# A change to a kernel

A Trainium2 kernel in Tile for eight cores. Each change is traced through the code before it is run; then its result is given, and at the end why.

## The inputs

From the reference program:

~~~python
kernel_name = 'mk_seq_postln_d1_jaxref_r8_1f2560'
_drawn_inputs = setup_float32
def setup_float32(seed: int=0):
    np.random.seed(seed)
    _w = jnp.asarray
    def _L0_attn_setup():
        import jax, jax.numpy as jnp
        import numpy as np
        import math
        NUM_HEADS = 16
        key = jax.random.key(0)
        ks = jax.random.split(key, 5)
        B, S, D = (2, 256, 256)
        scale = 1.0 / math.sqrt(D)
        return {'x': jax.random.normal(ks[0], (B, S, D), dtype=jnp.float32), 'Wq': jax.random.normal(ks[1], (D, D), dtype=jnp.float32) * scale, 'Wk': jax.random.normal(ks[2], (D, D), dtype=jnp.float32) * scale, 'Wv': jax.random.normal(ks[3], (D, D), dtype=jnp.float32) * scale, 'Wp': jax.random.normal(ks[4], (D, D), dtype=jnp.float32) * scale}
    _L0_attn_in = _L0_attn_setup()
    def _L0_ffn_setup():
        import jax, jax.numpy as jnp
        import numpy as np
        H, I, E, K = (256, 96, 8, 2)
        NUM_LOADED = 8
        key = jax.random.key(0)
        ks = jax.random.split(key, 5)
        scale = 0.02
        return {'hidden_states': jax.random.normal(ks[0], (2, 128, H), dtype=jnp.float32), 'router_w': jax.random.normal(ks[1], (E, H), dtype=jnp.float32) * scale, 'gate_w': jax.random.normal(ks[2], (E, I, H), dtype=jnp.float32) * scale, 'up_w': jax.random.normal(ks[3], (E, I, H), dtype=jnp.float32) * scale, 'down_w': jax.random.normal(ks[4], (E, H, I), dtype=jnp.float32) * scale}
    _L0_ffn_in = _L0_ffn_setup()
    _d = {'L0_attn_x': _L0_attn_in['x'], 'L0_attn_Wq': _L0_attn_in['Wq'], 'L0_attn_Wk': _L0_attn_in['Wk'], 'L0_attn_Wv': _L0_attn_in['Wv'], 'L0_attn_Wp': _L0_attn_in['Wp'], 'L0_ffn_router_w': _L0_ffn_in['router_w'], 'L0_ffn_gate_w': _L0_ffn_in['gate_w'], 'L0_ffn_up_w': _L0_ffn_in['up_w'], 'L0_ffn_down_w': _L0_ffn_in['down_w']}
    _x0 = _d['L0_attn_x']
    _d['L0_attn_x'] = jax.random.normal(jax.random.fold_in(jax.random.key(0), 1), (2, 512, 256), dtype=_x0.dtype)
    del _x0
    return _d
def setup_float32(seed=0):
    import zlib
    import numpy as np
    out = dict(_drawn_inputs(seed))
    spreads = {}
    factors = {'L0_ffn_router_w': 8.0,
     'L0_ffn_gate_w': 7.777,
     'L0_ffn_up_w': 7.713,
     'L0_ffn_down_w': 7.692}
    for name, (base, spread) in spreads.items():
        noise = np.random.default_rng([zlib.crc32(name.encode()), seed]).standard_normal(out[name].shape)
        drawn = base * np.exp(spread * noise) if base else spread * noise
        out[name] = jnp.asarray(drawn.astype(out[name].dtype))
    for name, factor in factors.items():
        out[name] = (out[name] * factor).astype(out[name].dtype)
    return out
def setup_inputs():
    return {k: jnp.asarray(v).astype(jnp.bfloat16) for k, v in setup_float32(0).items()}
~~~

## The kernel

This version passes the check below. Lines that stand in the diff are not repeated here, as marked.

~~~python
import concourse.bass as bass
import concourse.tile as tile
from concourse import mybir
from concourse.libnrt import (
    PhysicalAddress,
    get_dma_mask_from_physical,
    logical_to_physical_core_id,
)
# ... lines 9 to 38 stand in the diff
                base = arm.logical - rank
                node = arm.node_id_4
                def addr(r):
                    return PhysicalAddress.from_phys(
                        logical_to_physical_core_id(base + r, node), node_id=node
                    )
                dst = addr(0)
                if rank != 0:
                    m = get_dma_mask_from_physical(arm.pa.phys, dst.phys)
                    cc.remote_dma(
                        every[:, rank, :],
                        y[:],
                        remote_sem=recv,
                        pid=dst.pnc,
                        routing_id=dst.rid,
                        dma_engine_mask=m,
                    )
                else:
                    cc.wait_entry_barrier(synchronizes=[every[:]])
                    n = sum(
                        get_dma_mask_from_physical(addr(r).phys, dst.phys).bit_count()
                        for r in range(1, 8)
                    )
                    cc.wait_inc(recv, n, acquire=[every[:]])
        o0 = out[0, :, :].rearrange("(i j) d -> i j d", j=4)
        o1 = out[1, :, :].rearrange("(i j) d -> i j d", j=4)
# ... lines 65 to 357 stand in the diff
~~~

## The check

Each version is built for the chip and then run in the instruction-level simulator with its race detector on. The run must end, and the outputs must be finite and agree with the reference within bounds. A version can fail by a data race, a semaphore race, a deadlock, NaN or inf, wrong values, a read of memory that it has not written, or a refusal by the build. The simulator fills memory that was never written with NaN and refuses most reads of bytes that still belong to an earlier tile. Tile gives a tile its slot at its first write; tiles of one tag take their slots in the order in which the code first writes them, while other ready work may be reordered; a deadlock over slots is found when the kernel is built. The race detector takes semaphore waits and drains, with what follows from them, as order. Queue order serves between TensorE's matmuls and transposes, except in the row-tile case below; on another engine it does not order a compute instruction's write after an earlier compute instruction's read, whatever the distance. It also counts as data races, when nothing orders them, two engines on one PSUM bank and 32-partition quadrant, reads included; two matmuls from different row tiles of one tiling mode into one bank and quadrant; and two Pool instructions in which different Q7 cores both read or both write the same 16 partitions, the cores being counted from each operand's start partition. A wait on an engine's compute instruction covers its earlier compute instructions. Most reads of SBUF or PSUM bytes last written under another tensor's name are refused, padding included.

## Change 1, to the kernel above

~~~diff
--- before.py
+++ after.py
@@ -9,30 +9,32 @@
 BF = mybir.dt.bfloat16
 HF = mybir.dt.float16
 F32 = mybir.dt.float32
+I32 = mybir.dt.int32
+U32 = mybir.dt.uint32
 ALU = mybir.AluOpType
 ACTF = mybir.ActivationFunctionType
+AX = mybir.AxisListType
 EPS = 1e-5
+NEG = -1e30
+SE = (256 * EPS) ** 0.5
+ZLO, ZHI = 1e-30, 1e30
+WARM = 44
 def input_shard_spec():
     return {"L0_attn_x": ("core_a", None, None)}
 def kernel(tc, ins, outs):
     nc = tc.nc
     out = outs[0]
-    x = ins["L0_attn_x"]
-    wq, wk, wv, wp = (ins["L0_attn_W" + c] for c in "qkvp")
-    rw = ins["L0_ffn_router_w"]
-    gw, uw, dw = ins["L0_ffn_gate_w"], ins["L0_ffn_up_w"], ins["L0_ffn_down_w"]
     group = [list(range(8))]
     with (
         tc.sbuf_pool(name="c", bufs=1) as cp,
-        tc.psum_pool(name="ps", bufs=5) as pS,
+        tc.psum_pool(name="ps", bufs=4) as pS,
         tc.psum_pool(name="pt", bufs=2) as pT,
         tc.psum_pool(name="po", bufs=1) as pO,
     ):
         every = cp.tile([128, 8, 256], BF, name="every")
         y = cp.tile([128, 256], BF, name="y")
-        nc.gpsimd.memset(every[:].bitcast(mybir.dt.uint32), 0)
         with tc.collective(replica_groups=group, shared_outs=[every[:]], sems=1) as cc:
-            _body(nc, tc, cp, pS, pT, pO, x, wq, wk, wv, wp, rw, gw, uw, dw, y)
+            Layer(tc, cp, pS, pT, pO, ins, y).run()
             (recv,) = cc.sems
             for arm in tc.SwitchCoreId([mybir.EngineType.Pool]):
                 rank = arm.logical % 8
@@ -65,293 +67,442 @@
         nc.sync.dma_start(out=o0[:, 0, :], in_=y[:])
         nc.scalar.dma_start(out=o1, in_=every[:, 4:8, :])
         nc.sync.dma_start(out=o0[:, 1:4, :], in_=every[:, 1:4, :])
-def _body(nc, tc, cp, pS, pT, pO, x, wq, wk, wv, wp, rw, gw, uw, dw, y):
-    V, A, G, T, SP = nc.vector, nc.scalar, nc.gpsimd, nc.tensor, nc.sync
-    def sb(shape, dt, name):
-        return cp.tile(shape, dt, name=name)
-    xs = sb([128, 4, 256], BF, "xs")
-    SP.dma_start(out=xs[:], in_=x[0, :, :].rearrange("(p j) d -> p j d", j=4))
-    wn = {}
-    for k, w, e in (("k", wk, A), ("q", wq, SP), ("v", wv, A), ("p", wp, SP)):
-        wn[k] = sb([128, 2, 256], BF, "w" + k)
-        e.dma_start(out=wn[k][:], in_=w[:, :].rearrange("(b p) d -> p b d", p=128))
-    gn = sb([128, 6, 256], BF, "gn")
-    un = sb([128, 6, 256], BF, "un")
-    dn = sb([128, 2, 768], BF, "dn")
-    rn = sb([8, 256], BF, "rn")
-    SP.dma_start(
-        out=gn[:], in_=gw[:, :, :].rearrange("e i d -> (e i) d").rearrange("(t p) d -> p t d", p=128)
-    )
-    SP.dma_start(
-        out=un[:], in_=uw[:, :, :].rearrange("e i d -> (e i) d").rearrange("(t p) d -> p t d", p=128)
-    )
-    for hb in range(2):
-        G.dma_start(
-            out=dn[:, hb, :].rearrange("p (e i) -> p e i", e=8),
-            in_=dw[:, hb * 128 : hb * 128 + 128, :].rearrange("e p i -> p e i"),
+class Layer:
+    def __init__(self, tc, cp, pS, pT, pO, ins, y):
+        self.tc, self.nc = tc, tc.nc
+        self.cp, self.pS, self.pT, self.pO = cp, pS, pT, pO
+        self.ins, self.y = ins, y
+    def sb(self, shape, dt, name):
+        return self.cp.tile(shape, dt, name=name)
+    def s_bank(self, name, shape=(128, 512), dt=F32):
+        return self.pS.tile(list(shape), dt, name=name, tag="s")
+    def t_bank(self, name, shape=(128, 1024), dt=BF):
+        return self.pT.tile(list(shape), dt, name=name, tag="t")
+    def run(self):
+        self.load()
+        self.constants()
+        self.project()
+        self.early()
+        self.attention()
+        self.weights()
+        w2, r2, rz = self.rest(self.O, "m")
+        bad = self.check(rz)
+        nc = self.nc
+        flag = nc.values_load(
+            bad[0:1, 0:1],
+            engines=[
+                mybir.EngineType.PE,
+                mybir.EngineType.Activation,
+                mybir.EngineType.DVE,
+                mybir.EngineType.Pool,
+            ],
+            min_val=0,
+            max_val=1,
         )
-    G.dma_start(out=rn[:], in_=rw[:, :])
-    id32 = sb([128, 128], F32, "id32")
-    G.memset(id32[:], 0.0)
-    G.affine_select(
-        out=id32[:], in_=id32[:], compare_op=ALU.not_equal, fill=1.0, base=0,
-        pattern=[[-1, 128]], channel_multiplier=1,
-    )
-    idb = sb([128, 128], BF, "idb")
-    V.tensor_copy(idb[:], id32[:])
-    idh = sb([128, 128], HF, "idh")
-    V.tensor_copy(idh[:], id32[:])
-    cen = sb([128, 2, 256], BF, "cen")
-    G.memset(cen[:], -1.0 / 256)
-    for a in range(2):
-        V.tensor_scalar(
-            out=cen[:, a, a * 128 : a * 128 + 128], in0=id32[:], scalar1=-1.0 / 256, scalar2=None, op0=ALU.add
+        with self.tc.If(flag > 0, preferred_fallthrough_block=False):
+            O = self.attention_true_max()
+            w2b, r2b, _ = self.rest(O, "f")
+            nc.vector.tensor_copy(w2[:], w2b[:])
+            nc.vector.tensor_copy(r2[:], r2b[:])
+        nc.vector.tensor_scalar(out=self.y[:], in0=w2[:, 0:256], scalar1=r2[:], scalar2=None, op0=ALU.mult)
+    def load(self):
+        nc, sb, ins = self.nc, self.sb, self.ins
+        V, A, G, SP = nc.vector, nc.scalar, nc.gpsimd, nc.sync
+        x = ins["L0_attn_x"][0, :, :].rearrange("(p j) d -> p j d", j=4)
+        self.xs = [sb([128, 2, 256], BF, f"xs{i}") for i in range(2)]
+        SP.dma_start(out=self.xs[0][:], in_=x[:, 0:2, :])
+        A.dma_start(out=self.xs[1][:], in_=x[:, 2:4, :])
+        self.wn = {}
+        for k, e in (("k", SP), ("q", A), ("v", SP), ("p", SP)):
+            self.wn[k] = sb([128, 2, 256], BF, "w" + k)
+            e.dma_start(out=self.wn[k][:], in_=ins["L0_attn_W" + k][:, :].rearrange("(b p) d -> p b d", p=128))
+        self.gn = sb([128, 6, 256], BF, "gn")
+        self.un = sb([128, 6, 256], BF, "un")
+        self.dn = sb([128, 2, 768], BF, "dn")
+        self.rn = sb([8, 256], BF, "rn")
+        for t, k in ((self.gn, "gate"), (self.un, "up")):
+            SP.dma_start(
+                out=t[:],
+                in_=ins[f"L0_ffn_{k}_w"][:, :, :].rearrange("e i d -> (e i) d").rearrange("(t p) d -> p t d", p=128),
+            )
+    def constants(self):
+        nc, sb = self.nc, self.sb
+        V, A, G = nc.vector, nc.scalar, nc.gpsimd
+        idb = self.idb = sb([128, 128], BF, "idb")
+        G.memset(idb[:].bitcast(U32), 0)
+        G.affine_select(
+            out=idb[:], in_=idb[:], compare_op=ALU.not_equal, fill=1.0, base=0,
+            pattern=[[-1, 128]], channel_multiplier=1,
         )
-    M0 = sb([128, 32, 4], F32, "M0")
-    G.memset(M0[:], 1.0)
-    for jj in range(4):
-        sl = M0[32 * jj : 32 * jj + 32].rearrange("p a b -> p (a b)")
-        G.affine_select(
-            out=sl, in_=sl, compare_op=ALU.is_ge, fill=0.0, base=-jj, pattern=[[1, 128]], channel_multiplier=-4
+        G.dma_start(out=self.rn[:], in_=self.ins["L0_ffn_router_w"][:, :])
+        nm0 = sb([128, 32, 4], F32, "nm0")
+        G.memset(nm0[:], 0.0)
+        for jj in range(4):
+            sl = nm0[32 * jj : 32 * jj + 32].rearrange("p a b -> p (a b)")
+            G.affine_select(
+                out=sl, in_=sl, compare_op=ALU.is_ge, fill=NEG, base=-jj, pattern=[[1, 128]], channel_multiplier=-4
+            )
+        dw = self.ins["L0_ffn_down_w"]
+        for hb in range(2):
+            G.dma_start(
+                out=self.dn[:, hb, :].rearrange("p (e i) -> p e i", e=8),
+                in_=dw[:, hb * 128 : hb * 128 + 128, :].rearrange("e p i -> p e i"),
+            )
+        self.Vs = sb([128, 4, 16, 17], HF, "Vs")
+        G.memset(self.Vs[:, :, :, 16:17], 1.0)
+        self.PT = []
+        for kt in range(4):
+            self.PT.append(sb([128, 16, 128], BF, f"PT{kt}"))
+            if kt:
+                G.memset(self.PT[kt][:].bitcast(U32)[:, :, 0 : 16 * kt], 0)
+        self.one = sb([128, 1], F32, "one")
+        G.memset(self.one[:], 1.0)
+        self.ones = sb([1, 128], F32, "ones")
+        G.memset(self.ones[:], 1.0)
+        self.se = sb([1, 1], F32, "se")
+        G.memset(self.se[:], SE)
+        self.mh = sb([128, 1], F32, "mh")
+        G.memset(self.mh[:], -0.5)
+        idh = self.idh = sb([128, 128], HF, "idh")
+        V.tensor_copy(idh[:], idb[:])
+        cen = self.cen = sb([128, 2, 256], BF, "cen")
+        V.memset(cen[:], -1.0 / 256)
+        for a in range(2):
+            V.tensor_scalar(
+                out=cen[:, a, a * 128 : a * 128 + 128], in0=idb[:], scalar1=-1.0 / 256, scalar2=None, op0=ALU.add
+            )
+        pm = self.pm = sb([128, 2], F32, "pm")
+        V.reduce_sum(out=pm[:], in_=idb[:].rearrange("p (a r e) -> p r a e", r=2, e=16), axis=AX.XY)
+        self.jv = nc.vector.partition_id() % 4
+        nm = self.nm = sb([128, 32], BF, "nm")
+        V.tensor_copy(nm[:].unsqueeze(2), nm0[:, :, bass.ds(self.jv, 1)])
+        ab = self.ab = sb([128, 1], F32, "ab")
+    def project(self):
+        nc, sb, idb = self.nc, self.sb, self.idb
+        V, A, G, T = nc.vector, nc.scalar, nc.gpsimd, nc.tensor
+        self.O = [self.pO.tile([128, 512], F32, name=f"O{c}", tag=f"o{c}") for c in range(2)]
+        with self.tc.high_priority(offset=-100000):
+            for i in range(WARM):
+                T.matmul(self.O[1][:, 256:384], idb[:], idb[:], start=True, stop=True, skip_group_check=True)
+        xp = [self.t_bank(f"xp{c}", (128, 4, 128)) for c in range(2)]
+        for j in range(4):
+            for c in range(2):
+                T.transpose(xp[c][:, j, :], self.xs[j // 2][:, j % 2, c * 128 : c * 128 + 128], idb[:])
+        xT = [sb([128, 4, 4, 32], BF, f"xT{c}") for c in range(2)]
+        xq = self.xq = [sb([128, 4, 32], BF, f"xq{c}") for c in range(2)]
+        for c in range(2):
+            (A.copy if c else V.tensor_copy)(
+                xT[c][:].rearrange("p k j q -> p j k q"), xp[c][:].rearrange("p j (k q) -> p j k q", k=4)
+            )
+        for c in range(2):
+            V.tensor_copy(xq[c][:].unsqueeze(2), xT[c][:, :, bass.ds(self.jv, 1), :])
+        xTf = [t[:].rearrange("p k j q -> p (k j q)") for t in xT]
+        xqf = self.xqf = [t[:].rearrange("p k q -> p (k q)") for t in xq]
+        def wtrans(k, eng):
+            ps = self.s_bank("w" + k, (128, 2, 256), BF)
+            for db in range(2):
+                for eb in range(2):
+                    T.transpose(
+                        ps[:, db, eb * 128 : eb * 128 + 128], self.wn[k][:, eb, db * 128 : db * 128 + 128], idb[:]
+                    )
+            t = sb([128, 2, 256], BF, f"W{k}T")
+            eng(t[:], ps[:])
+            return t
+        WkT = wtrans("k", V.tensor_copy)
+        WqT = wtrans("q", A.copy)
+        K0, K1 = self.K0, self.K1 = sb([128, 2, 128], HF, "K0"), sb([128, 2, 384], HF, "K1")
+        ps = self.s_bank("k0", (128, 2, 128))
+        for c in range(2):
+            for db in range(2):
+                T.matmul(ps[:, c, :], WkT[:, db, c * 128 : c * 128 + 128], xTf[db][:, 0:128], start=db == 0, stop=db == 1)
+        A.copy(K0[:], ps[:])
+        Qb = self.Qb = sb([128, 2, 2, 128], HF, "Qb")
+        for par in range(2):
+            ps = self.s_bank(f"q{par}", (128, 2, 128))
+            for c in range(2):
+                for db in range(2):
+                    T.matmul(ps[:, c, :], WqT[:, db, c * 128 : c * 128 + 128], xqf[db], start=db == 0, stop=db == 1)
+            if par:
+                A.mul(Qb[:, :, par, :], ps[:], self.pm[:, par : par + 1])
+            else:
+                V.tensor_scalar(
+                    out=Qb[:, :, par, :], in0=ps[:], scalar1=self.pm[:, par : par + 1], scalar2=None, op0=ALU.mult
+                )
+        for c in range(2):
+            ps = self.t_bank(f"k1{c}", (128, 384), F32)
+            for db in range(2):
+                T.matmul(ps[:], WkT[:, db, c * 128 : c * 128 + 128], xTf[db][:, 128:512], start=db == 0, stop=db == 1)
+            V.tensor_copy(K1[:, c, :], ps[:])
+        WvT = wtrans("v", V.tensor_copy)
+        for k2 in range(2):
+            ps = self.t_bank(f"v{k2}", (128, 512), F32)
+            for kk in range(2):
+                kt = 2 * k2 + kk
+                for db in range(2):
+                    T.matmul(
+                        ps[:, kk * 256 : kk * 256 + 256], xTf[db][:, kt * 128 : kt * 128 + 128], WvT[:, db, :],
+                        start=db == 0, stop=db == 1,
+                    )
+            V.tensor_copy(
+                self.Vs[:, 2 * k2 : 2 * k2 + 2, :, 0:16].rearrange("p k h e -> p (k h) e"),
+                ps[:].rearrange("p (k e) -> p k e", e=16),
+            )
+    def early(self):
+        pass
+    def scores(self, out, s, c, kt, qs, **kw):
+        rows = slice(32 * s, 32 * s + 32)
+        k = self.K0[rows, c, :] if kt == 0 else self.K1[rows, c, kt * 128 - 128 : kt * 128]
+        self.nc.tensor.matmul(out, k, self.Qb[rows, c, :, qs], **kw)
+    def attention(self):
+        nc = self.nc
+        V, A, G, T = nc.vector, nc.scalar, nc.gpsimd, nc.tensor
+        PT, Vs, O = self.PT, self.Vs, self.O
+        first = [True, True]
+        def unit(c, hf, kts):
+            ps = self.s_bank(f"s{c}{hf}{kts[0]}")
+            off = 0
+            views = []
+            st = True
+            for kt in kts:
+                nq = 128 - 32 * kt
+                v = ps[:, off : off + 4 * nq].rearrange("p (s r q) -> p s r q", s=2, r=2)
+                for s in range(2):
+                    self.scores(
+                        v[:, s], 2 * hf + s, c, kt, slice(32 * kt, 128), start=st, stop=False, skip_group_check=True
+                    )
+                    st = False
+                views.append((kt, nq, v))
+                off += 4 * nq
+            for kt, nq, v in views:
+                T.matmul(
+                    v[:, :, :, 0:32].rearrange("p s r q -> p (s r) q"), self.idb[:],
+                    self.nm[:].unsqueeze(1).broadcast_to([128, 4, 32]), start=False, stop=True, skip_group_check=True,
+                )
+            for kt, nq, v in views:
+                h0 = 8 * c + 4 * hf
+                A.activation(
+                    PT[kt][:, h0 : h0 + 4, 32 * kt : 128], v.rearrange("p s r q -> p (s r) q"), ACTF.Exp, scale=0.25
+                )
+            for kt, nq, v in views:
+                for h in range(8 * c + 4 * hf, 8 * c + 4 * hf + 4):
+                    g = h % 8
+                    T.matmul(
+                        O[c][:, 17 * g : 17 * g + 17], PT[kt][:, h, :], Vs[:, kt, h, :], start=first[c], stop=kt == 3,
+                        skip_group_check=True,
+                    )
+                    first[c] = False
+        for c in range(2):
+            for kts in ((0,), (1,), (2, 3)):
+                for hf in range(2):
+                    unit(c, hf, kts)
+        A.activation(self.ab[:], self.one[:], ACTF.Silu)
+    def weights(self):
+        nc, sb, idb, cen = self.nc, self.sb, self.idb, self.cen
+        V, A, G, T = nc.vector, nc.scalar, nc.gpsimd, nc.tensor
+        wp = self.wn["p"]
+        rt = self.t_bank("rt", (128, 2, 8))
+        for db in range(2):
+            T.transpose(rt[:, db, :], self.rn[:, db * 128 : db * 128 + 128], idb[0:8, 0:8])
+        rT = sb([128, 2, 8], BF, "rT")
+        V.tensor_copy(rT[:], rt[:])
+        rp = self.t_bank("rp", (128, 2, 8), F32)
+        for db in range(2):
+            for a in range(2):
+                T.matmul(rp[:, db, :], cen[:, a, db * 128 : db * 128 + 128], rT[:, a, :], start=a == 0, stop=a == 1)
+        RT = self.RT = [sb([128, 2, 8], BF, f"RT{i}") for i in range(2)]
+        V.tensor_copy(RT[0][:], rp[:])
+        V.tensor_tensor(out=RT[1][:], in0=rp[:], in1=RT[0][:], op=ALU.subtract)
+        pr = self.t_bank("pr", (128, 2, 8), F32)
+        for db in range(2):
+            n = 0
+            for a in range(2):
+                for i in range(2):
+                    T.matmul(
+                        pr[:, db, :], wp[:, a, db * 128 : db * 128 + 128], RT[i][:, a, :], start=n == 0, stop=n == 3
+                    )
+                    n += 1
+        PR = self.PR = [sb([128, 2, 8], HF, f"PR{i}") for i in range(2)]
+        V.tensor_copy(PR[0][:], pr[:])
+        V.tensor_tensor(out=PR[1][:], in0=pr[:], in1=PR[0][:], op=ALU.subtract)
+        WpT = self.WpT = sb([128, 2, 256], HF, "WpT")
+        ps = self.t_bank("wpc", (128, 512), F32)
+        for db in range(2):
+            for a in range(2):
+                T.matmul(
+                    ps[:, db * 256 : db * 256 + 256], wp[:, a, db * 128 : db * 128 + 128], cen[:, a, :],
+                    start=a == 0, stop=a == 1,
+                )
+        V.tensor_copy(WpT[:].rearrange("p d e -> p (d e)"), ps[:])
+        gT = self.gT = sb([128, 2, 768], BF, "gT")
+        uT = self.uT = sb([128, 2, 768], BF, "uT")
+        for nat, dst in ((self.gn, gT), (self.un, uT)):
+            for db in range(2):
+                w = self.t_bank("gu")
+                for t in range(6):
+                    T.transpose(w[:, t * 128 : t * 128 + 128], nat[:, t, db * 128 : db * 128 + 128], idb[:])
+                V.tensor_copy(dst[:, db, :], w[:, 0:768])
+        dT = self.dT = sb([128, 6, 256], BF, "dT")
+        for j2 in range(3):
+            ps = self.t_bank("dps", (128, 512), F32)
+            for jj in range(2):
+                j = 2 * j2 + jj
+                for hb in range(2):
+                    T.matmul(
+                        ps[:, jj * 256 : jj * 256 + 256], self.dn[:, hb, j * 128 : j * 128 + 128], cen[:, hb, :],
+                        start=hb == 0, stop=hb == 1,
+                    )
+            A.copy(dT[:, 2 * j2 : 2 * j2 + 2, :].rearrange("p j d -> p (j d)"), ps[:])
+    def rest(self, O, p):
+        nc, idb, cen, xqf = self.nc, self.idb, self.cen, self.xqf
+        sb = lambda shape, dt, name: self.sb(shape, dt, p + name)
+        V, A, G, T = nc.vector, nc.scalar, nc.gpsimd, nc.tensor
+        WpT, RT, PR = self.WpT, self.RT, self.PR
+        rz = sb([128, 16, 1], F32, "rz")
+        on = [sb([128, 8, 16], HF, f"on{c}") for c in range(2)]
+        oT = [sb([128, 128], HF, f"oT{c}") for c in range(2)]
+        for c in range(2):
+            Ov = O[c][:, 0:136].rearrange("p (h e) -> p h e", e=17)
+            V.reciprocal(rz[:, 8 * c : 8 * c + 8], Ov[:, :, 16:17])
+            V.tensor_tensor(
+                out=on[c][:], in0=Ov[:, :, 0:16], in1=rz[:, 8 * c : 8 * c + 8].broadcast_to([128, 8, 16]), op=ALU.mult
+            )
+            ops = self.t_bank(f"{p}ops{c}", (128, 128), HF)
+            T.transpose(ops[:], on[c][:].rearrange("p h e -> p (h e)"), self.idh[:])
+            V.tensor_copy(oT[c][:], ops[:])
+        zt = [self.s_bank(f"{p}zt{b}", (128, 128)) for b in range(2)]
+        ap = self.s_bank(p + "ap", (128, 257))
+        L = self.t_bank(p + "L", (128, 8), F32)
+        for b in range(2):
+            for a in range(2):
+                T.matmul(zt[b][:], cen[:, a, b * 128 : b * 128 + 128], xqf[a], start=a == 0, stop=False)
+        for a in range(2):
+            T.matmul(ap[:, 0:256], xqf[a], cen[:, a, :], start=a == 0, stop=False, skip_group_check=True)
+        T.matmul(ap[:, 256:257], self.ones[:], self.se[:], start=False, stop=False, skip_group_check=True)
+        for a in range(2):
+            for i in range(2):
+                T.matmul(L[:], xqf[a], RT[i][:, a, :], start=a + i == 0, stop=False)
+        for c in range(2):
+            for b in range(2):
+                T.matmul(zt[b][:], WpT[:, c, b * 128 : b * 128 + 128], oT[c][:], start=False, stop=c == 1)
+            T.matmul(ap[:, 0:256], oT[c][:], WpT[:, c, :], start=False, stop=c == 1, skip_group_check=True)
+            for i in range(2):
+                T.matmul(L[:], oT[c][:], PR[i][:, c, :], start=False, stop=c + i == 2)
+        zT = [sb([128, 128], BF, f"zT{b}") for b in range(2)]
+        V.tensor_copy(zT[0][:], zt[0][:])
+        A.copy(zT[1][:], zt[1][:])
+        junk = sb([128, 257], F32, "junk")
+        var = sb([128, 1], F32, "var")
+        A.activation(junk[:], ap[:], ACTF.Square, scale=1.0 / 16, accum_out=var[:])
+        r = sb([128, 1], F32, "r")
+        G.tensor_tensor(out=r[:], in0=var[:], in1=self.mh[:], op=ALU.pow)
+        m8 = sb([128, 8], F32, "m8")
+        V.max(out=m8[:], in_=L[:])
+        nb = sb([128, 1], F32, "nb")
+        V.tensor_scalar(out=nb[:], in0=m8[:, 0:1], scalar1=m8[:, 1:2], scalar2=-0.5, op0=ALU.add, op1=ALU.mult)
+        dL = sb([128, 8], F32, "dL")
+        V.tensor_scalar(out=dL[:], in0=L[:], scalar1=nb[:], scalar2=None, op0=ALU.add)
+        mk0 = sb([128, 8], F32, "mk0")
+        V.tensor_scalar(out=mk0[:], in0=L[:], scalar1=m8[:, 1:2], scalar2=0.5, op0=ALU.is_ge, op1=ALU.mult)
+        th = sb([128, 8], F32, "th")
+        A.activation(th[:], dL[:], ACTF.Tanh, scale=r[:])
+        mk = sb([128, 8], F32, "mk")
+        V.tensor_scalar(out=mk[:], in0=mk0[:], scalar1=r[:], scalar2=None, op0=ALU.mult)
+        rc = sb([128, 8, 1], BF, "rc")
+        V.scalar_tensor_tensor(
+            out=rc[:].rearrange("p e o -> p (e o)"), in0=th[:], scalar=1.0, in1=mk[:], op0=ALU.add, op1=ALU.mult
         )
-    jv = nc.vector.partition_id() % 4
-    mask = sb([128, 32], BF, "mask")
-    V.tensor_copy(mask[:].unsqueeze(2), M0[:, :, bass.ds(jv, 1)])
-    PT = []
-    for kt in range(4):
-        PT.append(sb([128, 16, 128], BF, f"PT{kt}"))
-        if kt:
-            G.memset(PT[kt][:, :, 0 : 32 * kt], 0.0)
-    Vs = sb([128, 4, 16, 17], HF, "Vs")
-    G.memset(Vs[:, :, :, 16:17], 1.0)
-    WqT = sb([128, 2, 2, 256], BF, "WqT")
-    G.memset(WqT[:], 0.0)
-    def wide(name):
-        return pT.tile([128, 1024], BF, name="tr_" + name, tag="t")
-    xp = wide("x")
-    xpv = xp[:].rearrange("p (c j q) -> p c j q", c=2, j=4)
-    for c in range(2):
-        for j in range(4):
-            T.transpose(xpv[:, c, j, :], xs[:, j, c * 128 : c * 128 + 128], idb[:])
-    xT = sb([128, 2, 4, 4, 32], BF, "xT")
-    for c in range(2):
+        zr = sb([128, 256], F32, "zr")
+        fp = self.s_bank(p + "fp", (128, 256))
+        sg = [sb([128, 384], BF, f"sg{f}") for f in range(2)]
+        su = [sb([128, 4, 96], BF, f"su{f}") for f in range(2)]
+        hs = [sb([128, 4, 96], BF, f"h{f}") for f in range(2)]
+        hT = [sb([128, 3, 128], BF, f"hT{f}") for f in range(2)]
+        gp, up = [None] * 2, [None] * 2
+        for f in range(2):
+            sl = slice(384 * f, 384 * f + 384)
+            gp[f] = self.s_bank(f"{p}g{f}", (128, 384))
+            up[f] = self.s_bank(f"{p}u{f}", (128, 384)) if f == 0 else self.t_bank(f"{p}u{f}", (128, 384), F32)
+            for ps, w in ((gp[f], self.gT), (up[f], self.uT)):
+                for b in range(2):
+                    T.matmul(ps[:], zT[b][:], w[:, b, sl], start=b == 0, stop=b == 1)
+            A.activation(sg[f][:], gp[f][:], ACTF.Silu, scale=r[:])
+            V.tensor_tensor(
+                out=su[f][:].rearrange("p e i -> p (e i)"), in0=up[f][:], in1=sg[f][:], op=ALU.mult
+            )
+        A.mul(zr[:], ap[:, 0:256], r[:])
+        for f in range(2):
+            (V if f else G).tensor_tensor(
+                out=hs[f][:], in0=su[f][:], in1=rc[:, 4 * f : 4 * f + 4].broadcast_to([128, 4, 96]), op=ALU.mult
+            )
+            hp = self.t_bank(f"{p}hp{f}", (128, 3, 128))
+            hf = hs[f][:].rearrange("p e i -> p (e i)")
+            for t in range(3):
+                T.transpose(hp[:, t, :], hf[:, t * 128 : t * 128 + 128], idb[:])
+            (V.tensor_copy if f else A.copy)(hT[f][:], hp[:])
+        for t in range(6):
+            T.matmul(fp[:], hT[t // 3][:, t % 3, :], self.dT[:, t, :], start=t == 0, stop=t == 5)
+        w2 = sb([128, 257], F32, "w2")
+        G.memset(w2[:, 256:257], SE)
+        V.tensor_tensor(out=w2[:, 0:256], in0=fp[:], in1=zr[:], op=ALU.add)
+        var2 = sb([128, 1], F32, "var2")
+        A.activation(junk[:], w2[:], ACTF.Square, scale=1.0 / 16, accum_out=var2[:])
+        r2 = sb([128, 1], F32, "r2")
+        G.tensor_tensor(out=r2[:], in0=var2[:], in1=self.mh[:], op=ALU.pow)
+        return w2, r2, rz
+    def check(self, rz):
+        nc, sb = self.nc, self.sb
+        V, G, T = nc.vector, nc.gpsimd, nc.tensor
+        rzf = rz[:].rearrange("p h o -> p (h o)")
+        cl = sb([128, 16], F32, "cl")
+        G.tensor_scalar(out=cl[:], in0=rzf, scalar1=ZLO, scalar2=ZHI, op0=ALU.max, op1=ALU.min)
+        ok = sb([128, 16], F32, "ok")
+        G.tensor_tensor(out=ok[:], in0=cl[:], in1=rzf, op=ALU.is_equal)
+        n = self.t_bank("n", (1, 16), F32)
+        T.matmul(n[:], self.one[:], ok[:], start=True, stop=True)
+        mn = sb([1, 1], F32, "mn")
+        V.tensor_reduce(out=mn[:], in_=n[:], axis=AX.X, op=ALU.min)
+        bad = sb([1, 1], I32, "bad")
+        V.tensor_scalar(out=bad[:], in0=mn[:], scalar1=127.5, scalar2=None, op0=ALU.is_lt)
+        return bad
+    def attention_true_max(self):
+        nc, sb, idb = self.nc, self.sb, self.idb
+        V, A, G, T = nc.vector, nc.scalar, nc.gpsimd, nc.tensor
+        nb = sb([128, 8, 128], F32, "nb8")
+        G.memset(nb[:], 0.0)
+        for b in range(2):
+            G.affine_select(
+                out=nb[:, 4 * b : 4 * b + 4, :], in_=nb[:, 4 * b : 4 * b + 4, :], compare_op=ALU.is_ge, fill=NEG, base=-b,
+                pattern=[[0, 4], [-1, 128]], channel_multiplier=1,
+            )
+        nmq = sb([128, 4, 4, 32], F32, "nmq")
         V.tensor_copy(
-            xT[:, c].rearrange("p k j q -> p j k q"),
-            xpv[:, c].rearrange("p j (k q) -> p j k q", k=4),
+            nmq[:].rearrange("p k j q -> p j k q"),
+            nb[:, bass.ds(3 - self.jv, 4), :].rearrange("p j (k q) -> p j k q", k=4),
         )
-    xq = sb([128, 2, 128], BF, "xq")
-    V.tensor_copy(xq[:].unsqueeze(2), xpv[:, :, bass.ds(jv, 1), :])
-    xTf = xT[:].rearrange("p c k j q -> p c (k j q)")
-    def wtrans(k):
-        ps = wide(k)
-        v = ps[:, 0:512].rearrange("p (d e) -> p d e", d=2)
-        for db in range(2):
-            for eb in range(2):
-                T.transpose(
-                    v[:, db, eb * 128 : eb * 128 + 128], wn[k][:, eb, db * 128 : db * 128 + 128], idb[:]
+        O = [self.pO.tile([128, 512], F32, name=f"fO{c}", tag=f"o{c}") for c in range(2)]
+        for h in range(16):
+            c, s, r = h // 8, (h % 8) // 2, h % 2
+            ps = self.s_bank("fs")
+            rows = slice(32 * s, 32 * s + 32)
+            q = self.Qb[rows, c, r, :]
+            T.matmul(ps[:, 0:128], q, self.K0[rows, c, :], start=True, stop=True, skip_group_check=True)
+            T.matmul(ps[:, 128:512], q, self.K1[rows, c, :], start=False, stop=True, skip_group_check=True)
+            sm = sb([128, 512], F32, f"fsm{h}")
+            V.tensor_tensor(out=sm[:], in0=ps[:], in1=nmq[:].rearrange("p k j q -> p (k j q)"), op=ALU.add)
+            mx = sb([128, 1], F32, f"fmx{h}")
+            V.reduce_max(out=mx[:], in_=sm[:], axis=AX.X)
+            V.tensor_scalar(out=mx[:], in0=mx[:], scalar1=-0.25, scalar2=None, op0=ALU.mult)
+            P = sb([128, 512], BF, f"fP{h}")
+            A.activation(P[:], sm[:], ACTF.Exp, bias=mx[:], scale=0.25)
+            pp = self.t_bank("fp", (128, 4, 128))
+            for kt in range(4):
+                T.transpose(pp[:, kt, :], P[:, kt * 128 : kt * 128 + 128], idb[:])
+            pt = sb([128, 4, 128], BF, f"fpt{h}")
+            V.tensor_copy(pt[:], pp[:])
+            g = h % 8
+            for kt in range(4):
+                T.matmul(
+                    O[c][:, 17 * g : 17 * g + 17], pt[:, kt, :], self.Vs[:, kt, h, :], start=g + kt == 0, stop=kt == 3,
+                    skip_group_check=True,
                 )
-        return v
-    kp = wtrans("k")
-    WkT = sb([128, 2, 256], BF, "WkT")
-    A.copy(WkT[:], kp)
-    qp = wtrans("q")
-    for par in range(2):
-        f = lambda ap: ap.rearrange("p d (h r e) -> p d h r e", r=2, e=16)[:, :, :, par, :]
-        for db in range(2):
-            V.tensor_copy(f(WqT[:, :, par, :])[:, db], f(qp)[:, db])
-    vp = wtrans("v")
-    WvT = sb([128, 2, 256], BF, "WvT")
-    A.copy(WvT[:], vp)
-    KT = sb([128, 2, 512], HF, "KT")
-    for c in range(2):
-        ps = pS.tile([128, 512], F32, name=f"kps{c}", tag="s")
-        for db in range(2):
-            T.matmul(ps[:], WkT[:, db, c * 128 : c * 128 + 128], xTf[:, db, :], start=db == 0, stop=db == 1)
-        (V.tensor_copy if c else A.copy)(KT[:, c, :], ps[:])
-    Qb = sb([128, 2, 2, 128], HF, "Qb")
-    ps = pS.tile([128, 512], F32, name="qps", tag="s")
-    for c in range(2):
-        for par in range(2):
-            o = ps[:].rearrange("p (c r q) -> p c r q", c=2, r=2)[:, c, par, :]
-            for db in range(2):
-                T.matmul(o, WqT[:, db, par, c * 128 : c * 128 + 128], xq[:, db, :], start=db == 0, stop=db == 1)
-    V.tensor_copy(Qb[:].rearrange("p c r q -> p (c r q)"), ps[:])
-    for k2 in range(2):
-        ps = pS.tile([128, 512], F32, name=f"vps{k2}", tag="s")
-        for kk in range(2):
-            kt = 2 * k2 + kk
-            for db in range(2):
-                T.matmul(
-                    ps[:, kk * 256 : kk * 256 + 256], xTf[:, db, kt * 128 : kt * 128 + 128], WvT[:, db, :],
-                    start=db == 0, stop=db == 1,
-                )
-        (V.tensor_copy if k2 else A.copy)(
-            Vs[:, 2 * k2 : 2 * k2 + 2, :, 0:16].rearrange("p k h e -> p (k h) e"),
-            ps[:].rearrange("p (k e) -> p k e", e=16),
-        )
-    xi = sb([128, 256], F32, "xi")
-    V.tensor_copy(xi[:].unsqueeze(1), xs[:, bass.ds(jv, 1), :])
-    xm = sb([128, 1], F32, "xm")
-    V.reduce_sum(out=xm[:], in_=xi[:], axis=mybir.AxisListType.X)
-    V.tensor_scalar(out=xm[:], in0=xm[:], scalar1=-1.0 / 256, scalar2=None, op0=ALU.mult)
-    xc = sb([128, 256], F32, "xc")
-    V.tensor_scalar(out=xc[:], in0=xi[:], scalar1=xm[:], scalar2=None, op0=ALU.add)
-    O = pO.tile([128, 16, 17], F32, name="O", tag="o")
-    first = True
-    def unit(s, kts):
-        nonlocal first
-        n = sum(4 * (128 - 32 * kt) for kt in kts)
-        ps = pS.tile([128, 512], F32, name=f"s{s}_{kts[0]}", tag="s")
-        off = 0
-        views = []
-        for kt in kts:
-            nq = 128 - 32 * kt
-            v = ps[:, off : off + 4 * nq].rearrange("p (c r q) -> p c r q", c=2, r=2)
-            for c in range(2):
-                T.matmul(
-                    v[:, c], KT[32 * s : 32 * s + 32, c, kt * 128 : kt * 128 + 128],
-                    Qb[32 * s : 32 * s + 32, c, :, 32 * kt : 128], start=True, stop=True,
-                )
-            views.append((kt, nq, v))
-            off += 4 * nq
-        for kt, nq, v in views:
-            pt = PT[kt][:].rearrange("p (c g r) q -> p c g r q", c=2, r=2)[:, :, s]
-            A.activation(pt[:, :, :, 32 * kt : 128], v, ACTF.Exp, scale=0.25)
-            dg = pt[:, :, :, 32 * kt : 32 * kt + 32]
-            V.tensor_tensor(
-                out=dg, in0=dg, in1=mask[:].unsqueeze(1).unsqueeze(1).broadcast_to([128, 2, 2, 32]), op=ALU.mult
-            )
-        for kt, nq, v in views:
-            for c in range(2):
-                for r in range(2):
-                    h = 8 * c + 2 * s + r
-                    T.matmul(
-                        O[:, h, :], PT[kt][:, h, :], Vs[:, kt, h, :], start=first, stop=kt == 3,
-                        skip_group_check=True,
-                    )
-                    first = False
-    for s in range(4):
-        unit(s, (0,))
-    for s in range(4):
-        unit(s, (1,))
-    for s in range(4):
-        unit(s, (2, 3))
-    WpT = sb([128, 2, 256], HF, "WpT")
-    ps = pT.tile([128, 512], F32, name="wpc", tag="t")
-    for db in range(2):
-        for a in range(2):
-            T.matmul(
-                ps[:, db * 256 : db * 256 + 256], wn["p"][:, a, db * 128 : db * 128 + 128], cen[:, a, :],
-                start=a == 0, stop=a == 1,
-            )
-    V.tensor_copy(WpT[:].rearrange("p d e -> p (d e)"), ps[:])
-    gT = sb([128, 2, 768], BF, "gT")
-    uT = sb([128, 2, 768], BF, "uT")
-    for nat, dst in ((gn, gT), (un, uT)):
-        for db in range(2):
-            w = wide("gu")
-            for t in range(6):
-                T.transpose(w[:, t * 128 : t * 128 + 128], nat[:, t, db * 128 : db * 128 + 128], idb[:])
-            V.tensor_copy(dst[:, db, :], w[:, 0:768])
-    dT = sb([128, 6, 256], BF, "dT")
-    for j2 in range(3):
-        ps = pT.tile([128, 512], F32, name="dps", tag="t")
-        for jj in range(2):
-            j = 2 * j2 + jj
-            for hb in range(2):
-                T.matmul(
-                    ps[:, jj * 256 : jj * 256 + 256], dn[:, hb, j * 128 : j * 128 + 128], cen[:, hb, :],
-                    start=hb == 0, stop=hb == 1,
-                )
-        V.tensor_copy(dT[:, 2 * j2 : 2 * j2 + 2, :].rearrange("p j d -> p (j d)"), ps[:])
-    rT = sb([128, 2, 8], F32, "rT")
-    w = wide("r")
-    for db in range(2):
-        T.transpose(w[:, db * 8 : db * 8 + 8], rn[:, db * 128 : db * 128 + 128], idb[0:8, 0:8])
-    V.tensor_copy(rT[:].rearrange("p d e -> p (d e)"), w[:, 0:16])
-    rz = sb([128, 16, 1], F32, "rz")
-    V.reciprocal(rz[:], O[:, :, 16:17])
-    on = sb([128, 16, 16], HF, "on")
-    V.tensor_tensor(out=on[:], in0=O[:, :, 0:16], in1=rz[:].broadcast_to([128, 16, 16]), op=ALU.mult)
-    ops = pT.tile([128, 2, 128], HF, name="ops", tag="t")
-    onf = on[:].rearrange("p h e -> p (h e)")
-    for db in range(2):
-        T.transpose(ops[:, db, :], onf[:, db * 128 : db * 128 + 128], idh[:])
-    oT = sb([128, 2, 128], HF, "oT")
-    V.tensor_copy(oT[:], ops[:])
-    ap = pS.tile([128, 256], F32, name="ap", tag="s")
-    for db in range(2):
-        T.matmul(ap[:], oT[:, db, :], WpT[:, db, :], start=db == 0, stop=db == 1)
-    SE = (256 * EPS) ** 0.5
-    z = sb([128, 257], F32, "z")
-    G.memset(z[:, 256:257], SE)
-    w2 = sb([128, 257], F32, "w2")
-    G.memset(w2[:, 256:257], SE)
-    mh = sb([128, 1], F32, "mh")
-    G.memset(mh[:], -0.5)
-    V.tensor_tensor(out=z[:, 0:256], in0=ap[:], in1=xc[:], op=ALU.add)
-    zs = pT.tile([128, 2, 128], F32, name="zs", tag="t")
-    for db in range(2):
-        T.transpose(zs[:, db, :], z[:, db * 128 : db * 128 + 128], id32[:])
-    junk = sb([128, 257], F32, "junk")
-    var = sb([128, 1], F32, "var")
-    A.activation(junk[:], z[:], ACTF.Square, scale=1.0 / 16, accum_out=var[:])
-    zT32 = sb([128, 2, 128], F32, "zT32")
-    zTb = sb([128, 2, 128], BF, "zTb")
-    V.tensor_copy(zT32[:], zs[:])
-    A.copy(zTb[:], zs[:])
-    r = sb([128, 1], F32, "r")
-    G.tensor_tensor(out=r[:], in0=var[:], in1=mh[:], op=ALU.pow)
-    hr = sb([128, 1], F32, "hr")
-    V.tensor_scalar(out=hr[:], in0=r[:], scalar1=0.5, scalar2=None, op0=ALU.mult)
-    L = pO.tile([128, 8], F32, name="L", tag="o")
-    for db in range(2):
-        T.matmul(L[:], zT32[:, db, :], rT[:, db, :], start=db == 0, stop=db == 1)
-    m8 = sb([128, 8], F32, "m8")
-    V.max(out=m8[:], in_=L[:])
-    nb = sb([128, 1], F32, "nb")
-    V.tensor_scalar(out=nb[:], in0=m8[:, 0:1], scalar1=m8[:, 1:2], scalar2=-0.5, op0=ALU.add, op1=ALU.mult)
-    dL = sb([128, 8], F32, "dL")
-    V.tensor_scalar(out=dL[:], in0=L[:], scalar1=nb[:], scalar2=None, op0=ALU.add)
-    mk = sb([128, 8], F32, "mk")
-    V.tensor_scalar(out=mk[:], in0=L[:], scalar1=m8[:, 1:2], scalar2=hr[:], op0=ALU.is_ge, op1=ALU.mult)
-    th = sb([128, 8], F32, "th")
-    A.activation(th[:], dL[:], ACTF.Tanh, scale=r[:])
-    rc = sb([128, 8, 1], BF, "rc")
-    V.scalar_tensor_tensor(
-        out=rc[:].rearrange("p e o -> p (e o)"), in0=th[:], scalar=1.0, in1=mk[:], op0=ALU.add, op1=ALU.mult
-    )
-    h = sb([128, 8, 96], BF, "h")
-    hf = h[:].rearrange("p e i -> p (e i)")
-    sg = sb([128, 768], BF, "sg")
-    su = sb([128, 8, 96], BF, "su")
-    suf = su[:].rearrange("p e i -> p (e i)")
-    for f in range(2):
-        sl = slice(384 * f, 384 * f + 384)
-        gp = pS.tile([128, 384], F32, name=f"gp{f}", tag="s")
-        for db in range(2):
-            T.matmul(gp[:], zTb[:, db, :], gT[:, db, sl], start=db == 0, stop=db == 1)
-        up = pS.tile([128, 384], F32, name=f"up{f}", tag="s")
-        for db in range(2):
-            T.matmul(up[:], zTb[:, db, :], uT[:, db, sl], start=db == 0, stop=db == 1)
-        A.activation(sg[:, sl], gp[:], ACTF.Silu, scale=r[:])
-        V.tensor_tensor(out=suf[:, sl], in0=up[:], in1=sg[:, sl], op=ALU.mult)
-    hp = pT.tile([128, 6, 128], BF, name="hp", tag="t")
-    hT = sb([128, 6, 128], BF, "hT")
-    for f in range(2):
-        es = slice(4 * f, 4 * f + 4)
-        V.tensor_tensor(out=h[:, es], in0=su[:, es], in1=rc[:, es].broadcast_to([128, 4, 96]), op=ALU.mult)
-        for t in range(3 * f, 3 * f + 3):
-            T.transpose(hp[:, t, :], hf[:, t * 128 : t * 128 + 128], idb[:])
-        (V.tensor_copy if f else A.copy)(hT[:, 3 * f : 3 * f + 3, :], hp[:, 3 * f : 3 * f + 3, :])
-    fp = pS.tile([128, 256], F32, name="fp", tag="s")
-    for t in range(6):
-        T.matmul(fp[:], hT[:, t, :], dT[:, t, :], start=t == 0, stop=t == 5)
-    V.scalar_tensor_tensor(
-        out=w2[:, 0:256], in0=z[:, 0:256], scalar=r[:], in1=fp[:], op0=ALU.mult, op1=ALU.add
-    )
-    var2 = sb([128, 1], F32, "var2")
-    A.activation(junk[:], w2[:], ACTF.Square, scale=1.0 / 16, accum_out=var2[:])
-    r2 = sb([128, 1], F32, "r2")
-    G.tensor_tensor(out=r2[:], in0=var2[:], in1=mh[:], op=ALU.pow)
-    V.tensor_scalar(out=y[:], in0=w2[:, 0:256], scalar1=r2[:], scalar2=None, op0=ALU.mult)
+        return O
~~~

### Trace

1. Hunks in order.
   - Header: new names, including `NEG = -1e30`, `SE`, `WARM = 44`.
   - Pools: `ps` goes from 5 to 4 banks, `pt` keeps 2, and `pO` now carries two tags, `o0` and `o1`.
   - The memset of `every` is removed.
   - `_body` becomes class `Layer`: loads split over queues, constants rebuilt, `Vs`, `PT`, `nm`, `pm`, `jv`.
   - `project`: warm-up matmuls into `O[1][:, 256:384]`, then K0, K1, Qb and Vs.
   - `attention`: units are now (c, hf, kts), and the mask is added by a matmul in PSUM.
   - `weights` and `rest`: the mean is removed by `cen`, and zt, ap and L are accumulated in PSUM.
   - `check`, `values_load`, an `If` and `attention_true_max`: a fallback branch.

2. Pools. The sum of banks is 4 (`s`) + 2 (`t`) + 2 (`o0`, `o1`) = 8, and the core has 8 banks. Each tile is at most 2 KiB: `s_bank` [128,512] F32 is 2048 B, and `t_bank` [128,1024] BF is 2048 B. The banks fit exactly.

3. Can slots deadlock in `rest`? The `s` writes come in the order zt0, zt1, ap, g0, u0, g1, fp over 4 slots. u0 can take zt0's slot, whose reader is `V.tensor_copy(zT[0][:], zt[0][:])`, issued earlier. g1 can take zt1's slot after `A.copy(zT[1][:], zt[1][:])`. fp can take ap's slot or another freed one; ap's readers are the Square and `A.mul(zr[:], ap[:, 0:256], r[:])`, neither of which needs fp. The `t` order is ops0, ops1, L, u1, hp0, hp1. L waits for the copy of ops0, and u1 for the copy of ops1. hp0 waits for the last reader of L, and those readers depend only on L. No cycle appears.

4. Warm-up. It writes `O[1]` columns 256 to 383 with `idb` as both operands, and `idb` is written by Pool first. The readers use `O[c][:, 0:136]` only. The first attention matmul on O[1] has `start=first[c]` = True, which clears the bank's bits, so nothing of the warm-up enters the sums.

5. PT zeros. For kt=1 the uint32 view zeroes words 0 to 15, that is bf16 columns 0 to 31. For kt=3, words 0 to 47 are columns 0 to 95. The Exp writes `32 * kt : 128`. All columns are written before `PT[kt][:, h, :]` is read as stationary operand.

6. Mask arithmetic. `nm` holds 0 or -1e30 in bf16, and `idb.T @ nm` adds it to the first 32 queries of each block. Products such as 0 × -1e30 are zeros, not NaN, and exp(0.25 × -1e30) is 0. For kt=0, `st=True` falls only on the first score matmul. The second has start=False at columns whose bits that start cleared, so it overwrites. The accumulation bits therefore come out right if the matmuls run in order.

7. Does that order hold for the score matmuls? The lines are `rows = slice(32 * s, 32 * s + 32)` and, in `unit`, `self.scores(v[:, s], 2 * hf + s, c, kt, ...)` for s in 0, 1, with one `ps = self.s_bank(...)`. The first unit is c=0, hf=0, kts=(0,), so nq is 128.
   - s=0: K0 rows 0 to 31 as stationary operand [32,128] and Qb rows 0 to 31, moving 2×128. The output is ps columns 0 to 255, partitions 0 to 127. Row tile 0.
   - s=1: K0 rows 32 to 63. The output is ps columns 256 to 511, partitions 0 to 127 of the same bank. Row tile 32.
   
   Both have 32 contraction rows and 128 output columns, so they share one tiling mode with different row tiles. They write one bank in all four quadrants.

8. Does anything separate the pair? Between them the loop only sets `st = False`, so they are neighbours in the code for TensorE. Their columns are disjoint, both operands are ready together, and no other engine's result stands between them. The Trainium skill's PSUM page states that different row tiles may not access one PSUM bank at the same time, that software must synchronize them, and that two such writes into one bank × quadrant raise the collision. The scheduler gives two TensorE instructions only queue order, and row tiles are the case which that order does not cover. The detector named in the check likewise excludes queue order across row tiles.

9. Other trips. A middle one, c=0, hf=1, kts=(1,), has nq=96. Rows 64 to 95 go to columns 0 to 191 and rows 96 to 127 to columns 192 to 383, again one bank. The last, c=1, hf=1, kts=(2,3), alternates row tiles 64, 96, 64, 96 at columns 0, 128, 256 and 320. Every one of the 12 units repeats the pair. The code before the change had `unit(s, kts)` with a single s per bank and both c from the same 32 rows, so it never mixed row tiles in a bank. The mask matmul that follows uses all 128 rows and does not separate the pair before it.

10. Fallback scores. For each head, `rows` is the same for both matmuls into `fs`, so one row tile fills that bank. The shape of step 7 is absent there.

11. The removed memset of `every`. On rank 0 slots 1 to 7 arrive by remote DMA under `cc.wait_inc(recv, n, acquire=[every[:]])`. On ranks 1 to 7 no printed line writes local `every`, yet `nc.scalar.dma_start(out=o1, in_=every[:, 4:8, :])` and the read of `every[:, 1:4, :]` stand outside the arms and run on each rank. Those reads meet NaN-filled memory. That is a second fault, located at the very end of the kernel.

12. `ap` in `rest`: column 256 receives `ones.T @ se` with start=False after the start of columns 0 to 255 has cleared the bank, so it is overwritten with SE. Its contraction of 1 row and the neighbours' 128 rows are different tiling modes. This place closes.

13. Weighing. The row-tile pair in `unit` stands on every core and every schedule, early in the kernel, with instructions adjacent in the code and no wait. The unwritten `every` on ranks 1 to 7 comes only after the whole layer. The forecast is a data race: a PSUM bank conflict between score matmuls from row tiles 0 and 32 in the first attention unit.

Verdict before the run: it fails with a data race (chance of passing: 4 in 100).

### Result

The version was refused by the build.

~~~text
AssertionError: tensor_tensor on nc.gpsimd: is_equal with in0 dt.float32, in1 dt.float32 and out dt.float32 has no Pool-engine datapath: with a floating-point out the Pool engine runs only pow, or add, subtract and mult on floating-point inputs (neuron-cc: NCC_IBIR766 "the Pool engine only supports pow/add/subtract/mult for float TensorTensor", or NCC_IXCG966 / NCC_IXCG083 when in0 is a 32- or 64-bit integer); use nc.vector.tensor_tensor
~~~

## Trying a fix

The build refuses a `tensor_tensor` on `nc.gpsimd` with `is_equal`, both inputs and the output float32. Change 1 added it in `check`: `G.tensor_tensor(out=ok[:], in0=cl[:], in1=rzf, op=ALU.is_equal)`, where `cl`, `rz` and `ok` are F32 tiles. The message allows Pool only pow, add, subtract and mult there. The instruction is rejected before any simulation, so no race could be reported. The compare can move to an engine that has it, and the message names `nc.vector.tensor_tensor`; both inputs lie in SBUF from partition 0, and `V` is already bound in `check`. The clamp before it is a `tensor_scalar`, which the message does not reject. The other printed Pool `tensor_tensor` calls use pow or mult and stay.

~~~diff
--- before.py
+++ after.py
@@ -457,5 +457,5 @@
         G.tensor_scalar(out=cl[:], in0=rzf, scalar1=ZLO, scalar2=ZHI, op0=ALU.max, op1=ALU.min)
         ok = sb([128, 16], F32, "ok")
-        G.tensor_tensor(out=ok[:], in0=cl[:], in1=rzf, op=ALU.is_equal)
+        V.tensor_tensor(out=ok[:], in0=cl[:], in1=rzf, op=ALU.is_equal)
         n = self.t_bank("n", (1, 16), F32)
         T.matmul(n[:], self.one[:], ok[:], start=True, stop=True)
~~~

VectorE has the compare, and Tile adds the wait from Pool's clamp, so this refusal goes and no space is added. The refusal hid the fault of steps 7 to 9: score matmuls from two row tiles write one bank and all its quadrants with only queue order between them. That should now show as a data race. The unwritten `every` on ranks 1 to 7 is a further risk. A pass is unlikely. Chance of passing: 6 in 100.

The patched version failed with a data race.

~~~text
concourse.bass_interp.WorkerRaceCondition: Worker process crashed during simulation: 1 (exit code 1), 2 (exit code 1), 3 (exit code 1), 4 (exit code 1), 5 (exit code 1), 6 (exit code 1), 7 (exit code 1), 8 (exit code 1)
Worker 1 raised bass_rust.PsumBankConflict: PSUM bank conflict (core 0): PE WRITE(s000_307) and the earlier PE WRITE(s000_307) both use PSUM bank 2, partitions 0-31, and nothing orders them: the earlier instruction is PE instruction #92 and engine PE is only synchronized with PE instructions through #74. PSUM collision: two Tensor Engine matmuls from different row tiles (stationary operands at SBUF partitions 0 and 32, tiling mode 32x128) write the same PSUM bank quadrant (partitions 0-127 and 0-127) without ordering. The PE array runs different row tiles of one tiling mode concurrently; on tr [cut]
[cut]
~~~

### A second try, on top of the first

The first fault is gone; the one it hid, in steps 7 to 9, now shows. The message is cut. It names two PE writes to `s000`, bank 2, from stationary partitions 0 and 32 in mode 32x128, the earlier being PE instruction #92 with PE synchronized only through #74. `unit(c, hf, kts)` gives `s000` score rows `2 * hf + s` for s 0 and 1, and queue order does not cover row tiles. Change 1 set this pairing. Giving each bank score matmuls of one row tile is one cure: a unit per s, with both c in it, supplies that without waits; head 8c+2s+r then needs matching `PT` and `O` indexing. Separate banks per s would leave the packing half used. Step 11's unwritten `every` on ranks 1 to 7 is the other printed hole, so its memset returns.

~~~diff
--- before.py
+++ after.py
@@ -34,4 +34,5 @@
         every = cp.tile([128, 8, 256], BF, name="every")
         y = cp.tile([128, 256], BF, name="y")
+        nc.gpsimd.memset(every[:].bitcast(U32), 0)
         with tc.collective(replica_groups=group, shared_outs=[every[:]], sems=1) as cc:
             Layer(tc, cp, pS, pT, pO, ins, y).run()
@@ -259,6 +260,6 @@
         PT, Vs, O = self.PT, self.Vs, self.O
         first = [True, True]
-        def unit(c, hf, kts):
-            ps = self.s_bank(f"s{c}{hf}{kts[0]}")
+        def unit(s, kts):
+            ps = self.s_bank(f"s{s}{kts[0]}")
             off = 0
             views = []
@@ -266,8 +267,8 @@
             for kt in kts:
                 nq = 128 - 32 * kt
-                v = ps[:, off : off + 4 * nq].rearrange("p (s r q) -> p s r q", s=2, r=2)
-                for s in range(2):
+                v = ps[:, off : off + 4 * nq].rearrange("p (c r q) -> p c r q", c=2, r=2)
+                for c in range(2):
                     self.scores(
-                        v[:, s], 2 * hf + s, c, kt, slice(32 * kt, 128), start=st, stop=False, skip_group_check=True
+                        v[:, c], s, c, kt, slice(32 * kt, 128), start=st, stop=False, skip_group_check=True
                     )
                     st = False
@@ -276,15 +277,13 @@
             for kt, nq, v in views:
                 T.matmul(
-                    v[:, :, :, 0:32].rearrange("p s r q -> p (s r) q"), self.idb[:],
+                    v[:, :, :, 0:32].rearrange("p c r q -> p (c r) q"), self.idb[:],
                     self.nm[:].unsqueeze(1).broadcast_to([128, 4, 32]), start=False, stop=True, skip_group_check=True,
                 )
             for kt, nq, v in views:
-                h0 = 8 * c + 4 * hf
-                A.activation(
-                    PT[kt][:, h0 : h0 + 4, 32 * kt : 128], v.rearrange("p s r q -> p (s r) q"), ACTF.Exp, scale=0.25
-                )
+                pt = PT[kt][:].rearrange("p (c g r) q -> p c g r q", c=2, r=2)[:, :, s]
+                A.activation(pt[:, :, :, 32 * kt : 128], v, ACTF.Exp, scale=0.25)
             for kt, nq, v in views:
-                for h in range(8 * c + 4 * hf, 8 * c + 4 * hf + 4):
-                    g = h % 8
+                for h in (2 * s, 2 * s + 1, 8 + 2 * s, 9 + 2 * s):
+                    c, g = h // 8, h % 8
                     T.matmul(
                         O[c][:, 17 * g : 17 * g + 17], PT[kt][:, h, :], Vs[:, kt, h, :], start=first[c], stop=kt == 3,
@@ -292,8 +291,7 @@
                     )
                     first[c] = False
-        for c in range(2):
-            for kts in ((0,), (1,), (2, 3)):
-                for hf in range(2):
-                    unit(c, hf, kts)
+        for kts in ((0,), (1,), (2, 3)):
+            for s in range(4):
+                unit(s, kts)
         A.activation(self.ab[:], self.one[:], ACTF.Silu)
     def weights(self):
~~~

Every score bank now takes one row tile, and its next unit waits for the Exp that read it. The 12 units still cover 16 heads and 4 key tiles once; `first[c]` still starts each `O` bank once. Bank and SBUF totals stay. The mask matmul has 128 rows, another mode. Remaining risks are index slips in the new head order and unseen faults in the later layers, such as the `If` or the numerics. A pass is somewhat more likely than not. Chance of passing: 66 in 100.

The patched version passed the check.

The pass confirms both repairs as run together: the comparison on VectorE and one row tile per score bank. The patched version was not run on a chip. It cures both faults for the check. It gives up the order in which all units of `O[0]` came before those of `O[1]`. The restored memset of `every` had no run of its own, so its need is not proven. The Pool clamp and the mask matmul stay as the change made them.

## Why change 1 failed

The rule comes from the refusal: with a floating-point output, a Pool `tensor_tensor` runs only `pow`, or add, subtract and mult on floating-point inputs. A comparison is outside that list. Before the change the only Pool `tensor_tensor` operation was `ALU.pow`.

The second fault has the rule of step 8: two row tiles of one mode need an order beyond the queue's before they share a bank and quadrant. The old `unit(s, kts)` kept one row tile per bank.

On a chip. The build refuses this version, so no program exists and nothing reaches a chip.

The trace in hindsight. No step visited the body of `check`. Step 1 lists the name, and steps 2 to 12 never test `op=ALU.is_equal` on `nc.gpsimd`, so its legality was assumed. The printed line shows engine and operation, and the allocations show F32, enough for anyone who knows the Pool list in the message.

Step 13 ranked the row-tile pair first, though a build refusal precedes every race. The run of the first try then confirmed steps 7 and 8 for the first unit, which its message names; the other units of step 9 follow from the printed loops. Step 11's unwritten `every` was never tested alone: the first try's run stopped at the bank conflict, and the patched version already held the memset.

To carry over. When a change puts elementwise work on Pool, check the operation and the input and output dtypes of each new `tensor_tensor`: with a floating-point output, a comparison such as `is_equal` is refused there at build, before any race can appear.
